# A change to a kernel

A Trainium2 kernel in raw Bass. Each change is traced through the code before it is run; then its result is given, and at the end why.

## The inputs

From the reference program:

~~~python
kernel_name = 'mk_sandwich_d1_jaxref_r8_91a45b'
~~~

The reference program's inputs, by name, type and shape:

~~~text
L0_attn_hidden_states: float32 [4, 512, 512]
L0_attn_q_codes: int32 [512, 4096]
L0_attn_q_scales: float32 [4, 4096]
L0_attn_k_codes: int32 [512, 1024]
L0_attn_k_scales: float32 [4, 1024]
L0_attn_v_codes: int32 [512, 1024]
L0_attn_v_scales: float32 [4, 1024]
L0_attn_o_codes: int32 [4096, 512]
L0_attn_o_scales: float32 [32, 512]
L0_ffn_gate_w: int32 [1376, 512]
L0_ffn_gate_s: float32 [1376]
L0_ffn_up_w: int32 [1376, 512]
L0_ffn_up_s: float32 [1376]
L0_ffn_down_w: int32 [512, 1376]
L0_ffn_down_s: float32 [512]
~~~

## The kernel

This version passes the check below. Parts that the changes do not touch are left out, as marked.

~~~python
import math
from contextlib import ExitStack
import concourse.bass as bass
from concourse import mybir
F32 = mybir.dt.float32
F16 = mybir.dt.float16
I32 = mybir.dt.int32
ALU = mybir.AluOpType
ACT = mybir.ActivationFunctionType
AX = mybir.AxisListType.X
P = 128
NB, S, D = 4, 512, 512
NH, NKV, HD = 32, 8, 128
GS = 128
HG = NH // NKV
KT = D // P
TT = S // P
NT = NB * TT
UNITS = NKV * NB
QW, KW = HG * HD, HD
GW = QW + 2 * KW
DFF = 1376
FT = -(-DFF // P)
FLAST = DFF - (FT - 1) * P
EPS = 1e-5
X_UP = 16.0
W_UP = 1024.0
P_UP = 4096.0
O_UP = 16.0
H_DOWN = 1.0 / 16.0
QK_UP = 16.0
SCORE_SCALE = float(HD) ** -0.5 / (QK_UP * QK_UP)
MASKED = 2.0 ** 30
NO_MINIMUM = 3.0e38
EXP_UP = math.log(P_UP)
GROUPS = ((3,), (2,), (1, 0))
ORDER = (3, 2, 1, 0)
NG = len(GROUPS)
DONE = (1, 2, 4)
S_AT = {3: (0, 0), 2: (1, 0), 1: (2, 0), 0: (2, 256)}
P_AT = {3: 0, 2: 512, 1: 896, 0: 1152}
PW = 1280
BLOCKS = PW // P
RING = 4
FULL = (("K",), ("Q0", "Q1"), ("Q2", "V"), ("Q3",))
LAST = (("Y0",), ("Y1",), ("Y2", "X0"), ("Y3", "X1"))
START = ("K", "Q0", "Q1", "Q2", "V", "Q3")
ROPED = tuple(piece for piece in START if piece != "V")
def slot_sequence(pieces):
    return ("O0", "O1", "O2") + pieces + ("O3",)
def sequence(slots):
    return tuple(x for pieces in slots for x in slot_sequence(pieces))
ENTRIES = len(sequence(FULL))
def place(slots, h, name):
    return sum(len(slot_sequence(p)) for p in slots[:h]) + slot_sequence(slots[h]).index(name)
def bank_of(U_parity, e):
    return (ENTRIES * U_parity + e) % RING
def pieces_before(U):
    return len(START) * (U + 1)
def outs_before(U):
    return HG * KT * U - 3 * KT
def made(U, r, h, slots):
    return [(U + 1, 1 - r, piece, bank_of(r, place(slots, h, piece)), pieces_before(U) + START.index(piece) + 1)
            for piece in slots[h] if piece[0] in "KVQ"]
def made_before(U, r, h, slots):
    return made(U, r, h - 1, slots) if h else made(U - 1, 1 - r, HG - 1, FULL)
def rope_index(V, piece):
    return len(ROPED) * V + ROPED.index(piece)
ROPE_BUF = {"K": 0, "Q0": 1, "Q1": 2, "Q2": 0, "Q3": 1}
BUF_USERS = {buf: tuple(piece for piece in ROPED if ROPE_BUF[piece] == buf) for buf in range(3)}
def swaps_landed(V, piece):
    users = BUF_USERS[ROPE_BUF[piece]]
    return 32 * (len(users) * V + users.index(piece) + 1)
def buffer_before(V, piece):
    users = BUF_USERS[ROPE_BUF[piece]]
    at = users.index(piece)
    return rope_index(V, users[at - 1]) + 1 if at else rope_index(V - 1, users[-1]) + 1
def after(eng, sem, value):
    if isinstance(value, int) and value <= 0:
        return
    eng.wait_ge(sem, value)
def flat(ap):
    return ap.rearrange("p a w -> p (a w)")
def layer(nc, x, w_codes, w_scales, o_codes, o_scales,
          gate_t, gate_s, up_t, up_s, down_t, down_s, cos_t, sin_t, ident_in, mask_in, out):
    ctx = ExitStack()
    with ctx:
        def sem(name):
            return ctx.enter_context(nc.semaphore(name))
        def psum(name, shape):
            return ctx.enter_context(nc.psum_tensor(name, shape, F32))
        def sb(name, shape, dt, where=ctx):
            return where.enter_context(nc.sbuf_tensor(name, shape, dt))
        ps_s = psum("ps_s", [P, 3, 512])
        ps_o = psum("ps_o", [P, 512])
# ... lines 96 to 229 left out
        def rows_of(t):
            return y[:, t // TT, :, (t % TT) * P:(t % TT + 1) * P]
        def w_product(n):
            return prob[:, n % 2, 0:GW] if isinstance(n, int) and n < KT else w_scale[:, n % 2, :]
        block = ctx.enter_context(nc.Block())
        @block.sync
        def _(sp):
            def load_x(b):
                sp.dma_start(xs[:, b * TT:(b + 1) * TT, :],
                             x[b].rearrange("(t p) d -> p t d", p=P)).then_inc(x_in[b], 16)
            def load_w(n, buf):
                if isinstance(n, int) and n < KT + 2:
                    after(sp, w_prod, n - 1)
                else:
                    sp.wait_ge(w_lod, n - 1)
                sp.sem_inc(sp_passed)
# ... lines 246 to 252 left out
            def load_o(m):
                after(sp, o_cent, m)
                sp.sem_inc(sp_passed)
                H = m & (NH - 1)
                sp.dma_start(o_code[:, :], o_codes[bass.ds(H * P, P), :]).then_inc(o_in, 16)
            def swap_halves(V, vpar, piece):
                buf = ROPE_BUF[piece]
                after(sp, rot_sum, buffer_before(V, piece))
                sp.sem_inc(sp_passed)
                sp.wait_ge(other_done, rope_index(V, piece) + 1)
                sp.sem_inc(sp_passed)
                sp.dma_start(swap[0:64, buf, :], other[64:128, buf, :]).then_inc(swap_in[buf], 16)
                sp.dma_start(swap[64:128, buf, :], other[0:64, buf, :]).then_inc(swap_in[buf], 16)
            def turn_p_hi(n, hp):
                after(sp, oq_ps, n - 1)
                sp.sem_inc(sp_passed)
                sp.wait_ge(p_hid, n + 1)
                sp.sem_inc(sp_passed)
                sp.dma_start_transpose(pt_hi[:, hp, :, :], p_hi[:, :]).then_inc(pt_hi_in, 16)
            def turn_p_lo(n, hp):
                sp.wait_ge(p_lod, n + 1)
                sp.sem_inc(sp_passed)
                sp.dma_start_transpose(pt_lo[:, hp, :, :], p_lo[:, :]).then_inc(pt_lo_in, 16)
            def turn_o(n, hp):
                after(sp, o_ps, (n - 1) * KT)
                sp.sem_inc(sp_passed)
                sp.wait_ge(oq_lod, n + 1)
                sp.sem_inc(sp_passed)
                sp.dma_start_transpose(ot[:, hp, :, :], flat(o_parts[:, :, :])).then_inc(ot_in, 16)
# ... lines 282 to 298 left out
            load_w(4, 0)
            swap_halves(0, 0, "Q0")
            load_w(5, 1)
            swap_halves(0, 0, "Q1")
            swap_halves(0, 0, "Q2")
            for t, src in ((gate_f, gate_s), (up_f, up_s)):
                sp.dma_start(t[:, :], src).then_inc(sc_in, 16)
            def load_res(t):
                after(sp, m_res, t - 1)
                sp.dma_start(xres[:, t % 2, :], x[t // TT, (t % TT) * P:(t % TT + 1) * P, :]).then_inc(res_in[t % 2], 16)
            def unit(U, r, slots=FULL, first=False, more=True, last=False):
                for h in range(HG):
                    n = U * HG + h
                    if first and h == 0:
                        swap_halves(0, 0, "Q3")
                    else:
                        for V, vpar, piece, bank, taken in made_before(U, r, h, slots):
                            if piece != "V":
                                swap_halves(V, vpar, piece)
                    turn_p_hi(n, h % 2)
                    turn_p_lo(n, h % 2)
                    if not (first and h < 2):
                        turn_o(n - 2, h % 2)
                    if first:
                        load_o(h + 1)
                    elif h == 1 and not last:
                        load_o(U + HG)
                    if h == 1 and more:
                        load_w(U + 6, r)
                    if last:
                        if h == 0:
                            sp.wait_ge(rot_sum, len(ROPED) * UNITS)
                        load_res(h)
            unit(0, 0, first=True)
            unit(1, 1)
            with sp.Fori(1, UNITS // 2 - 1) as p:
                for r in range(2):
                    unit(2 * p + r, r)
            unit(UNITS - 2, 0, more=False)
            unit(UNITS - 1, 1, slots=LAST, more=False, last=True)
            turn_o(UNITS * HG - 2, 0)
            turn_o(UNITS * HG - 1, 1)
# ... lines 341 to 352 left out
        def _(pool):
# ... lines 354 to 356 left out
            def rstd_batch(b):
                pool.wait_ge(ln_ve, b + 1)
                pool.tensor_tensor(rstd[:, :], ve[:, :], minus_half[:, :], ALU.pow).then_inc(ln_rstd, 1)
            def rope_add(V, vpar, piece, taken):
                buf = ROPE_BUF[piece]
                pool.wait_ge(piece_dve, taken)
                pool.sem_inc(pool_passed)
                pool.wait_ge(swap_in[buf], swaps_landed(V, piece))
                pool.sem_inc(pool_passed)
                pool.tensor_tensor(rot[:, buf, :], rot[:, buf, :], swap[:, buf, :], ALU.add).then_inc(rot_sum, 1)
            def rope_low(V, vpar, piece):
                buf = ROPE_BUF[piece]
                hi, lo = (k_hi[:, vpar, :], k_lo[:, vpar, :]) if piece == "K" else \
                    (q_hi[:, int(piece[1]), :], q_lo[:, int(piece[1]), :])
                pool.wait_ge(rot_hi, rope_index(V, piece) + 1)
                pool.sem_inc(pool_passed)
                pool.tensor_tensor(lo, rot[:, buf, :], hi, ALU.subtract).then_inc(rot_lo, 1)
            def p_low(n, hp):
                after(pool, pt_lo_in, 16 * n)
                pool.sem_inc(pool_passed)
                pool.wait_ge(p_hid, n + 1)
                pool.sem_inc(pool_passed)
                pool.tensor_tensor(p_lo[:, :], prob[:, hp, :], p_hi[:, :], ALU.subtract).then_inc(p_lod, 1)
            def o_low(n):
                after(pool, ot_in, 16 * n)
                pool.sem_inc(pool_passed)
                pool.wait_ge(oq_hid, n + 1)
                pool.sem_inc(pool_passed)
                pool.tensor_tensor(o_lo, o_f[:, :], o_hi, ALU.subtract).then_inc(oq_lod, 1)
            def start_rope(piece):
                rope_add(0, 0, piece, START.index(piece) + 1)
            for b in range(NB):
                pool.memset(y[:, b, :, :], 0.0).then_inc(y_zero, 1)
            rstd_batch(0)
            rstd_batch(1)
            start_rope("K")
            rstd_batch(2)
            rope_low(0, 0, "K")
            start_rope("Q0")
            rstd_batch(3)
            rope_low(0, 0, "Q0")
            start_rope("Q1")
            rope_low(0, 0, "Q1")
            start_rope("Q2")
            rope_low(0, 0, "Q2")
            def power(q):
                pool.wait_ge(m_ve, q + 1)
                pool.tensor_tensor(rstd[:, q % 4:q % 4 + 1], ve[:, q % 4:q % 4 + 1], minus_half[:, 0:1],
                                   ALU.pow).then_inc(m_rstd, 1)
            def unit(U, r, slots, last=False, first=False):
                for h in range(HG):
                    n = U * HG + h
                    p_low(n, h % 2)
                    if not (first and h < 2):
                        o_low(n - 2)
                    if first and h == 0:
                        start_rope("Q3")
                        rope_low(0, 0, "Q3")
                    else:
                        roped = [x for x in made_before(U, r, h, slots) if x[2] != "V"]
                        for V, vpar, piece, bank, taken in roped:
                            rope_add(V, vpar, piece, taken)
                        for V, vpar, piece, bank, taken in roped:
                            rope_low(V, vpar, piece)
                    if last and h:
                        power(2 * h - 1)
                    if last:
                        power(2 * h)
            unit(0, 0, FULL, first=True)
            unit(1, 1, FULL)
            pool.wait_ge(xt_lo, NT)
            pool.dma_start(gate_w[:, :, :], gate_t.rearrange("(k p) f -> p k f", p=P)).then_inc(ffn_in, 16)
            pool.dma_start(up_w[:, :, :], up_t.rearrange("(k p) f -> p k f", p=P)).then_inc(ffn_in, 16)
            with pool.Fori(1, UNITS // 2 - 1) as p:
                for r in range(2):
                    unit(2 * p + r, r, FULL)
            unit(UNITS - 2, 0, FULL)
            unit(UNITS - 1, 1, LAST, last=True)
            o_low(UNITS * HG - 2)
            power(2 * TT - 1)
            o_low(UNITS * HG - 1)
            full = (FT - 1) * P
            pool.wait_ge(oq_ps, UNITS * HG)
            pool.dma_start(down_w[:, 0:FT - 1, :], down_t[0:full, :].rearrange("(k p) f -> p k f", p=P)).then_inc(down_in, 16)
            pool.dma_start(down_w[0:FLAST, FT - 1, :], down_t[full:DFF, :]).then_inc(down_in, 16)
            for q in range(2 * TT, 3 * NT):
                power(q)
        @block.scalar
        def _(act):
            def w_high(n):
                act.wait_ge(w_prod, n + 1)
                act.activation(flat(w_hi[:, bass.ds(n & (2 * KT - 1), 1), :]), w_product(n), ACT.Copy,
                               scale=W_UP).then_inc(w_hid, 1)
            def o_centre(m):
                act.wait_ge(o_in, 16 * (m + 1))
                act.activation(flat(wo[:, bass.ds(m & (2 * HG - 1), 1), :]), o_code[:, :], ACT.Copy,
                               bias=-8.0).then_inc(o_cent, 1)
            def xt_high(b):
                for t in range(b * TT, (b + 1) * TT):
                    act.wait_ge(xt_ps, t + 1)
                    act.activation(x_hi[:, :, t * P:(t + 1) * P],
                                   row_bank[t % 3].rearrange("p (k c) -> p k c", k=KT),
                                   ACT.Copy, scale=X_UP).then_inc(xt_hi, 1)
            def rope_high(V, vpar, piece):
                buf = ROPE_BUF[piece]
                if piece == "K":
                    dst = k_hi[:, vpar, :]
                    after(act, s_ps, (V - 1) * HG * NG)
                else:
                    dst = q_hi[:, int(piece[1]), :]
                    after(act, s_ps, ((V - 1) * HG + int(piece[1]) + 1) * NG)
                act.wait_ge(rot_sum, rope_index(V, piece) + 1)
                act.activation(dst, rot[:, buf, :], ACT.Copy).then_inc(rot_hi, 1)
            def v_high(V, vpar, bank, taken):
                act.wait_ge(piece_ps, taken)
                after(act, oq_ps, (V - 1) * HG)
                act.activation(v_hi[:, vpar, :], ps_p[:, bank, :], ACT.Copy,
                               scale=O_UP / (X_UP * W_UP)).then_inc(v_hid, 1)
            def exps(n, hp, g):
                for i in GROUPS[g]:
                    a, w = P_AT[i], (i + 1) * P
                    act.wait_ge(bias_done, n * NG + g + 1)
                    act.activation(prob[:, hp, a:a + w], prob[:, hp, a:a + w], ACT.Exp,
                                   bias=exp_bias[:, hp, i:i + 1], scale=-1.0,
                                   accum_out=exp_sum[:, hp, i:i + 1]).then_inc(exp_done, 1)
            def p_high(n, hp):
                after(act, pt_hi_in, 16 * n)
                after(act, p_lod, n)
                act.wait_ge(exp_done, (n + 1) * TT)
                act.activation(p_hi[:, :], prob[:, hp, :], ACT.Copy).then_inc(p_hid, 1)
            def o_norm(n, h):
                act.wait_ge(oq_ps, n + 1)
                act.wait_ge(inv_done, n + 1)
                after(act, oq_lod, n)
                for i in range(TT):
                    act.activation(o_f[:, i * P:(i + 1) * P], ps_o[:, i * P:(i + 1) * P], ACT.Copy,
                                   scale=inv_sum[:, h, i:i + 1]).then_inc(oq_norm, 1)
                after(act, ot_in, 16 * n)
                act.wait_ge(oq_norm, (n + 1) * TT)
                act.activation(o_hi, o_f[:, :], ACT.Copy).then_inc(oq_hid, 1)
            def rows_out(t, bank):
                act.wait_ge(y_ps, t + 1)
                act.activation(rows_of(t), bank.rearrange("p (k c) -> p k c", k=KT), ACT.Copy).then_inc(y_read, 1)
            def xn_high(t, bank):
                act.wait_ge(m_xt, t + 1)
                act.activation(x_hi[:, :, t * P:(t + 1) * P], bank.rearrange("p (k c) -> p k c", k=KT),
                               ACT.Copy, scale=X_UP).then_inc(m_xhi, 1)
            w_high(0)
            xt_high(0)
            for n in range(1, KT):
                w_high(n)
            xt_high(1)
            rope_high(0, 0, "K")
            xt_high(2)
            act.wait_ge(table_in, 64)
            act.mul(mask[:, S - P:], mask[:, S - P:], -MASKED).then_inc(mask_set, 1)
            act.mul(wo_scale[:, :, :], wo_scale[:, :, :], 1.0 / O_UP).then_inc(sc_cv, 1)
            rope_high(0, 0, "Q0")
            o_centre(0)
            v_high(0, 0, START.index("V") % 2, START.index("V") + 1)
            rope_high(0, 0, "Q1")
            xt_high(3)
            rope_high(0, 0, "Q2")
            w_high(4)
            for g in range(NG):
                exps(0, 0, g)
            p_high(0, 0)
            def ffn_scales():
                act.wait_ge(sc_in, 32)
                act.mul(gate_f[:, :], gate_f[:, :], 1.0 / X_UP).then_inc(sc_cv, 1)
                act.mul(up_f[:, :], up_f[:, :], H_DOWN / X_UP).then_inc(sc_cv, 1)
            def unit(U, r, slots, last=False, first=False):
                for h in range(HG):
                    n = U * HG + h
                    if first and h:
                        o_centre(h)
                    if not (first and h < 2):
                        o_norm(n - 2, (h - 2) % HG)
                    if h == 3 and not last:
                        after(act, o_ps, outs_before(U) + 4)
                        o_centre(U + HG)
                    if h == 2 and not last:
                        act.wait_ge(piece_ps, pieces_before(U))
                        w_high(U + 5)
                    more = not (last and h == HG - 1)
                    if more:
                        exps(n + 1, (h + 1) % 2, 0)
                        exps(n + 1, (h + 1) % 2, 1)
                    if first and h == 0:
                        rope_high(0, 0, "Q3")
                    else:
                        for V, vpar, piece, bank, taken in made_before(U, r, h, slots):
                            if piece != "V":
                                rope_high(V, vpar, piece)
                    if more:
                        exps(n + 1, (h + 1) % 2, 2)
                        p_high(n + 1, (h + 1) % 2)
                    for V, vpar, piece, bank, taken in made(U, r, h, slots):
                        if piece == "V":
                            v_high(V, vpar, bank, taken)
                    for piece in slots[h]:
                        if piece[0] in "XY":
                            (xn_high if piece[0] == "X" else rows_out)(
                                int(piece[1]), ps_p[:, bank_of(r, place(slots, h, piece)), :])
            unit(0, 0, FULL, first=True)
            unit(1, 1, FULL)
            with act.Fori(1, UNITS // 2 - 1) as p:
                for r in range(2):
                    unit(2 * p + r, r, FULL)
            ffn_scales()
            unit(UNITS - 2, 0, FULL)
            unit(UNITS - 1, 1, LAST, last=True)
            o_norm(UNITS * HG - 2, HG - 2)
            o_norm(UNITS * HG - 1, HG - 1)
            xn_high(TT - 2, ps_p[:, 0, :])
            xn_high(TT - 1, ps_p[:, 1, :])
            act.wait_ge(sc_in, 48)
            act.mul(down_f[:, :], down_f[:, :], 1.0 / H_DOWN).then_inc(sc_cv, 1)
            act.wait_ge(sc_cv, 4)
            def hidden_high(c, f):
                j = c * FT + f
                rows = P if f < FT - 1 else FLAST
                act.wait_ge(hid_done, j + 1)
                after(act, d_ps, c * TT)
                act.activation(h_hi[0:rows, f, :], hid[0:rows, j % 2, :], ACT.Copy).then_inc(h_hid, 1)
            for c in range(NB):
                for f in range(FT):
                    j = c * FT + f
                    rows = P if f < FT - 1 else FLAST
                    if c + 1 < NB and f in (0, 2, 4, 6):
                        rows_out((c + 1) * TT + f // 2, turn_bank[0])
                    if c + 1 < NB and f in (4, 6, 8, 10):
                        xn_high((c + 1) * TT + (f - 4) // 2, turn_bank[1])
                    act.wait_ge(g_ps, j + 1)
                    after(act, hid_done, j - 1)
                    act.activation(silu[0:rows, j % 2, :], gu_bank[2 * (j % 2)][0:rows, :], ACT.Silu,
                                   scale=gate_f[0:rows, f:f + 1]).then_inc(silu_done, 1)
                    if f:
                        hidden_high(c, f - 1)
                hidden_high(c, FT - 1)
        @block.tensor
        def _(pe):
            pe.wait_ge(const_in, 16)
            def xt(b):
                for t in range(b * TT, (b + 1) * TT):
                    pe.wait_ge(ln_done, t + 1)
                    after(pe, xt_lo, t - 2)
                    for k in range(KT):
                        mm = pe.transpose(row_bank[t % 3][:, k * P:(k + 1) * P], xs[:, t, k * P:(k + 1) * P], ident[:, :])
                    mm.then_inc(xt_ps, 1)
            def by_half(weights):
                return weights.rearrange("p (g k) w -> p g k w", g=2)
            def project(V, batch, piece, bank):
                a = QW if piece == "K" else int(piece[1]) * HD
                half = (V >> 2) & 1
                x0 = batch * S
                for k in range(KT):
                    if isinstance(V, int) and V == 0:
                        pe.wait_ge(w_lod, k + 1)
                    wh, wl = (flat(by_half(part)[:, bass.ds(half, 1), k, a:a + HD]) for part in (w_hi, w_lo))
                    xh, xl = x_hi[:, k, x0:x0 + S], x_lo[:, k, x0:x0 + S]
                    pe.matmul(ps_p[:, bank, :], wh, xh, start=(k == 0), stop=False)
                    pe.matmul(ps_p[:, bank, :], wh, xl, start=False, stop=False)
                    mm = pe.matmul(ps_p[:, bank, :], wl, xh, start=False, stop=(k == KT - 1))
                mm.then_inc(piece_ps, 1)
            def project_v(V, batch, bank):
                half = (V >> 2) & 1
                x0 = batch * S
                a = QW + KW
                for k in range(KT):
                    wh, wl = (flat(by_half(part)[:, bass.ds(half, 1), k, a:a + HD]) for part in (w_hi, w_lo))
                    for i in range(TT):
                        o = ps_p[:, bank, i * HD:(i + 1) * HD]
                        xh, xl = (part[:, k, x0 + i * P:x0 + (i + 1) * P] for part in (x_hi, x_lo))
                        pe.matmul(o, xh, wh, start=(k == 0 and i == 0), stop=False)
                        pe.matmul(o, xh, wl, start=False, stop=False)
                        mm = pe.matmul(o, xl, wh, start=False, stop=(k == KT - 1 and i == TT - 1))
                mm.then_inc(piece_ps, 1)
            def output(U, h, hp, nt, bank):
                w = flat(by_half(wo)[:, bass.ds((U >> 2) & 1, 1), h, nt * P:(nt + 1) * P])
                pe.matmul(ps_p[:, bank, :], w, flat(ot[:, hp, 0:TT, :]), start=True, stop=False)
                pe.matmul(ps_p[:, bank, :], w, flat(ot[:, hp, TT:2 * TT, :]), start=False, stop=True).then_inc(o_ps, 1)
            def scores(n, U, upar, h, g):
                if g == 0:
                    pe.wait_ge(rot_lo, rope_index(U, f"Q{h}") + 1)
                    after(pe, low_done, n * TT)
                for i in GROUPS[g]:
                    bank, col = S_AT[i]
                    w = (i + 1) * P
                    o = ps_s[:, bank, col:col + w]
                    qh, ql = q_hi[:, h, i * P:(i + 1) * P], q_lo[:, h, i * P:(i + 1) * P]
                    pe.matmul(o, qh, k_hi[:, upar, 0:w], start=True, stop=False)
                    pe.matmul(o, qh, k_lo[:, upar, 0:w], start=False, stop=False)
                    mm = pe.matmul(o, ql, k_hi[:, upar, 0:w], start=False, stop=True)
                mm.then_inc(s_ps, 1)
            def attend(n, upar, hp, v_taken):
                after(pe, oq_norm, n * TT)
                pe.wait_ge(pt_hi_in, 16 * (n + 1))
                pe.wait_ge(pt_lo_in, 16 * (n + 1))
                pe.wait_ge(piece_dve, v_taken)
                for i in ORDER:
                    o = ps_o[:, i * P:(i + 1) * P]
                    for j in range(i + 1):
                        vh, vl = v_hi[:, upar, j * HD:(j + 1) * HD], v_lo[:, upar, j * HD:(j + 1) * HD]
                        ph, pl = (part[:, hp, P_AT[i] // P + j, :] for part in (pt_hi, pt_lo))
                        pe.matmul(o, ph, vh, start=(i == ORDER[0] and j == 0), stop=False)
                        pe.matmul(o, ph, vl, start=False, stop=False)
                        mm = pe.matmul(o, pl, vh, start=False, stop=(i == ORDER[-1]))
                mm.then_inc(oq_ps, 1)
            def turn_y(t, bank):
                for k in range(KT):
                    mm = pe.transpose(bank[:, k * P:(k + 1) * P],
                                      y[:, t // TT, k, (t % TT) * P:(t % TT + 1) * P], ident[:, :])
                mm.then_inc(y_ps, 1)
            def turn_xn(t, bank):
                pe.wait_ge(m_xn, t + 1)
                for k in range(KT):
                    mm = pe.transpose(bank[:, k * P:(k + 1) * P], xn[:, t % 2, k * P:(k + 1) * P], ident[:, :])
                mm.then_inc(m_xt, 1)
            def start_piece(j):
                after(pe, piece_dve, j - 1)
                if j == 0:
                    pe.wait_ge(xt_lo, TT)
                (project_v(0, 0, j % 2) if START[j] == "V" else project(0, 0, START[j], j % 2))
            xt(0)
            start_piece(0)
# ... lines 683 to 687 left out
            start_piece(4)
            for g in range(NG):
                scores(0, 0, 0, 0, g)
            xt(3)
            start_piece(5)
            def unit(U, b, slots, last=False, first=False):
                r = b % 2
                names = sequence(slots)
                idle = place(slots, 3, "O0") if first else 0
                def bank_free(e):
                    if first and e < RING + idle:
                        skipped = [x for x, name in enumerate(names[:idle]) if name[0] == "O"]
                        used = [x for x in range(e) if x not in skipped and bank_of(r, x) == bank_of(r, e)]
                        pe.wait_ge(piece_dve, len(START) + sum(q[0] in "KVQ" for q in names[:used[-1] + 1]) if used
                                   else len(START))
                        return
                    back = e - RING
                    ahead = names[back] if back >= 0 else sequence(FULL)[back]
                    if back < 0:
                        tail = sequence(FULL)[back + 1:] if back < -1 else ()
                        outs = outs_before(U) - sum(q[0] == "O" for q in tail)
                        pieces = pieces_before(U) - sum(q[0] in "KVQ" for q in tail)
                    else:
                        outs = outs_before(U) + sum(q[0] == "O" for q in names[:back + 1])
                        pieces = pieces_before(U) + sum(q[0] in "KVQ" for q in names[:back + 1])
                    if ahead[0] == "O":
                        after(pe, o_add, outs)
                    elif ahead[0] == "Y":
                        pe.wait_ge(y_read, int(ahead[1]) + 1)
                    elif ahead[0] == "X":
                        pe.wait_ge(m_xlo, int(ahead[1]) + 1)
                    else:
                        pe.wait_ge(piece_dve, pieces)
                def out_tile(n, h, nt):
                    if first and h < 3:
                        return
                    e = place(slots, h, f"O{nt}")
                    bank_free(e)
                    if nt == 0:
                        pe.wait_ge(ot_in, 16 * (n - 2))
                    if h < 3:
                        output(U - 1, h + 1, (h + 1) % 2, nt, bank_of(r, e))
                    else:
                        if first:
                            pe.wait_ge(o_cent, 1)
                        elif b == 0 and nt == 0:
                            pe.wait_ge(o_cent, U + HG)
                        output(U, 0, 0, nt, bank_of(r, e))
                for h in range(HG):
                    n = U * HG + h
                    more = not (last and h == HG - 1)
                    nxt = (n + 1, U, r, h + 1) if h < HG - 1 else (n + 1, U + 1, (r + 1) % 2, 0)
                    if h > 1:
                        attend(n - 2, r, h % 2, pieces_before(U - 1) + START.index("V") + 1)
                    elif not first:
                        attend(n - 2, 1 - r, h % 2, pieces_before(U - 2) + START.index("V") + 1)
                    if more:
                        scores(*nxt, 0)
                    out_tile(n, h, 0)
                    if more:
                        scores(*nxt, 1)
                    out_tile(n, h, 1)
                    if more:
                        scores(*nxt, 2)
                    out_tile(n, h, 2)
                    for piece in slots[h]:
                        e = place(slots, h, piece)
                        if first and h == 0:
                            pe.wait_ge(xt_lo, NT)
                        bank_free(e)
                        bank = ps_p[:, bank_of(r, e), :]
                        if piece[0] == "Y":
                            turn_y(int(piece[1]), bank)
                        elif piece[0] == "X":
                            turn_xn(int(piece[1]), bank)
                        else:
                            if b == NB - 1 and piece == START[0]:
                                pe.wait_ge(w_lod, U + 5)
                            if piece == "V":
                                project_v(U + 1, (b + 1) % NB, bank_of(r, e))
                            else:
                                project(U + 1, (b + 1) % NB, piece, bank_of(r, e))
                    out_tile(n, h, 3)
            unit(0, 0, FULL, first=True)
            unit(1, 1, FULL)
            with pe.Fori(0, UNITS // NB - 1) as p:
                for i in range(NB):
                    unit(NB * p + 2 + i, (2 + i) % NB, FULL)
            unit(UNITS - 2, NB - 2, FULL)
            unit(UNITS - 1, NB - 1, LAST, last=True)
            outs = outs_before(UNITS) + 3 * KT
            def last_output(h, nt, bank):
                if nt == 0:
                    pe.wait_ge(ot_in, 16 * ((UNITS - 1) * HG + h + 1))
                output(UNITS - 1, h, h % 2, nt, bank)
            attend(UNITS * HG - 2, (UNITS - 1) % 2, 0, 0)
            pe.wait_ge(m_xlo, 2)
            pe.wait_ge(y_read, TT)
            pe.wait_ge(o_add, outs - 3 * KT)
            for nt in range(KT):
                last_output(1, nt, nt)
            attend(UNITS * HG - 1, (UNITS - 1) % 2, 1, 0)
            pe.wait_ge(o_add, outs - 3 * KT + 1)
            turn_xn(TT - 2, ps_p[:, 0, :])
            pe.wait_ge(o_add, outs - 3 * KT + 2)
            turn_xn(TT - 1, ps_p[:, 1, :])
            for nt in range(KT):
                pe.wait_ge(o_add, outs - 2 * KT)
                if nt == 2:
                    pe.wait_ge(m_xlo, TT)
                last_output(2, nt, (nt + 2) % RING)
            for nt in range(KT):
                pe.wait_ge(o_add, outs - 2 * KT + nt + 1)
                last_output(3, nt, (nt + 2) % RING)
            pe.wait_ge(oq_norm, UNITS * HG * TT)
            pe.wait_ge(ffn_in, 32)
            for c in range(NB):
                for f in range(FT):
                    j = c * FT + f
                    rows = P if f < FT - 1 else FLAST
                    if f == 0:
                        pe.wait_ge(m_xlo, (c + 1) * TT)
                    if c + 1 < NB and f in (0, 2, 4, 6):
                        t = (c + 1) * TT + f // 2
                        pe.wait_ge(y_read, t)
                        if t == TT:
                            pe.wait_ge(o_add, outs)
                        turn_y(t, turn_bank[0])
# ... lines 816 to 828 left out
                for i in range(TT):
# ... lines 830 to 833 left out
                    for f in range(FT):
                        rows = P if f < FT - 1 else FLAST
                        w = down_w[0:rows, f, :]
                        if i == 0:
# ... lines 838 to 843 left out
        def _(dve):
            def w_low(n):
                dve.wait_ge(w_hid, n + 1)
                at = bass.ds(n & (2 * KT - 1), 1)
                dve.scalar_tensor_tensor(flat(w_lo[:, at, :]), w_product(n), W_UP, flat(w_hi[:, at, :]),
                                         ALU.mult, ALU.subtract).then_inc(w_lod, 1)
            def dequant(n, buf):
                dve.wait_ge(w_in[buf], 32 * ((n >> 1) + 1))
                if isinstance(n, int) and n < KT:
                    after(dve, w_lod, n - 1)
                dve.sem_inc(dve_passed)
                dve.scalar_tensor_tensor(w_product(n), w_code[:, buf, :], -8.0, w_scale[:, buf, :],
                                         ALU.add, ALU.mult).then_inc(w_prod, 1)
            def norm_stats(b):
                for i in range(TT):
                    dve.wait_ge(x_in[b], 16) if b else dve.wait_ge(x0_in[i], 16)
                    dve.bn_stats(stats[:, i, :], xs[:, b * TT + i, :]).then_inc(ln_stat, 1)
                for i in range(TT):
                    dve.wait_ge(ln_stat, 2 * TT * b + TT)
                    dve.bn_aggr(mv[:, i, :], stats[:, i, :]).then_inc(ln_stat, 1)
                dve.wait_ge(ln_stat, 2 * TT * (b + 1))
                dve.tensor_scalar(ve[:, :], mv[:, :, 1], EPS, None, ALU.add).then_inc(ln_ve, 1)
            def norm_rows(b):
                dve.wait_ge(ln_rstd, b + 1)
                for i in range(TT):
                    t = b * TT + i
                    dve.tensor_scalar(xs[:, t, :], xs[:, t, :], mv[:, i, 0:1], rstd[:, i:i + 1],
                                      ALU.subtract, ALU.mult).then_inc(ln_done, 1)
            def xt_low(b):
                for t in range(b * TT, (b + 1) * TT):
                    dve.wait_ge(xt_hi, t + 1)
                    dve.scalar_tensor_tensor(x_lo[:, :, t * P:(t + 1) * P],
                                             row_bank[t % 3].rearrange("p (k c) -> p k c", k=KT), X_UP,
                                             x_hi[:, :, t * P:(t + 1) * P], ALU.mult, ALU.subtract).then_inc(xt_lo, 1)
            def take(V, vpar, piece, bank, taken):
                if piece == "V":
                    dve.wait_ge(v_hid, V + 1)
                    dve.sem_inc(dve_passed)
                    dve.scalar_tensor_tensor(v_lo[:, vpar, :], ps_p[:, bank, :], O_UP / (X_UP * W_UP),
                                             v_hi[:, vpar, :], ALU.mult, ALU.subtract).then_inc(piece_dve, 1)
                else:
                    buf = ROPE_BUF[piece]
                    dve.wait_ge(piece_ps, taken)
                    dve.sem_inc(dve_passed)
                    after(dve, swap_in[buf], swaps_landed(V, piece) - 32)
                    dve.sem_inc(dve_passed)
                    dve.tensor_tensor(other[:, buf, :], ps_p[:, bank, :], sin[:, :], ALU.mult).then_inc(other_done, 1)
                    after(dve, rot_lo, buffer_before(V, piece))
                    dve.sem_inc(dve_passed)
                    dve.tensor_tensor(rot[:, buf, :], ps_p[:, bank, :], cos[:, :], ALU.mult).then_inc(piece_dve, 1)
            def start_piece(j):
                if j == 0:
                    dve.wait_ge(table_in, 64)
                take(0, 0, START[j], j % 2, j + 1)
            def add_output(U, b, h, nt, bank, n):
                dve.wait_ge(o_ps, n + 1)
                tile = y[:, b, nt, :]
                scale = wo_scale[:, bass.ds(((U >> 2) & (NKV - 1)) * HG + h, 1), nt]
                dve.scalar_tensor_tensor(tile, ps_p[:, bank, :], scale, tile, ALU.mult, ALU.add).then_inc(o_add, 1)
            def lows(n, hp, g):
                if g == 0:
                    after(dve, p_lod, n - 1)
                    dve.sem_inc(dve_passed)
                dve.wait_ge(s_ps, n * NG + g + 1)
                dve.sem_inc(dve_passed)
                for i in GROUPS[g]:
                    bank, col = S_AT[i]
                    w = (i + 1) * P
                    dve.tensor_tensor_reduce(prob[:, hp, P_AT[i]:P_AT[i] + w], ps_s[:, bank, col:col + w],
                                             mask[:, S - w:], -SCORE_SCALE, NO_MINIMUM, ALU.add, ALU.min,
                                             accum_out=low[:, hp, i:i + 1]).then_inc(low_done, 1)
            def bias(n, hp, g):
                first, count = min(GROUPS[g]), len(GROUPS[g])
                dve.wait_ge(low_done, n * TT + DONE[g])
                dve.sem_inc(dve_passed)
                dve.tensor_scalar(exp_bias[:, hp, first:first + count], low[:, hp, first:first + count], EXP_UP, None,
                                  ALU.add).then_inc(bias_done, 1)
            def invert(n, h):
                dve.wait_ge(exp_done, (n + 1) * TT)
                dve.reciprocal(inv_sum[:, h, :], exp_sum[:, h % 2, :]).then_inc(inv_done, 1)
# ... lines 924 to 950 left out
            dve.wait_ge(mask_set, 1)
            for g in range(NG):
                lows(0, 0, g)
                bias(0, 0, g)
# ... lines 955 to 958 left out
            def link(ins):
                step[0] += 1
                ins.then_inc(m_step, 1)
                dve.wait_ge(m_step, step[0])
            def statistics(source):
                q = asked[0] % 4
                asked[0] += 1
                link(dve.bn_stats(stats[:, q, :], source))
                link(dve.bn_aggr(mv[:, q, :], stats[:, q, :]))
                dve.tensor_scalar(ve[:, q:q + 1], mv[:, q, 1:2], EPS, None, ALU.add).then_inc(m_ve, 1)
            def newest():
                dve.wait_ge(m_rstd, asked[0])
                return (asked[0] - 1) % 4
            def rows_first(t):
                dve.wait_ge(y_read, t + 1)
                statistics(rows_of(t))
            def rows_add(t):
                q = newest()
                link(dve.tensor_scalar(rows_of(t), rows_of(t), mv[:, q, 0:1], rstd[:, q:q + 1],
                                       ALU.subtract, ALU.mult))
                dve.wait_ge(res_in[t % 2], 16 * (t // 2 + 1))
                dve.tensor_tensor(rows_of(t), rows_of(t), xres[:, t % 2, :].rearrange("p (k c) -> p k c", k=KT),
                                  ALU.add).then_inc(m_res, 1)
                dve.wait_ge(m_res, t + 1)
                statistics(rows_of(t))
            def to_xn(t):
                q = newest()
                if t == 0:
                    dve.wait_ge(rot_lo, len(ROPED) * UNITS)
                after(dve, m_xt, t - 1)
                dve.tensor_scalar(xn[:, t % 2, :].rearrange("p (k c) -> p k c", k=KT), rows_of(t), mv[:, q, 0:1],
                                  rstd[:, q:q + 1], ALU.subtract, ALU.mult).then_inc(m_xn, 1)
            def xn_low(t, bank):
                dve.wait_ge(m_xhi, t + 1)
                dve.scalar_tensor_tensor(x_lo[:, :, t * P:(t + 1) * P], bank.rearrange("p (k c) -> p k c", k=KT), X_UP,
                                         x_hi[:, :, t * P:(t + 1) * P], ALU.mult, ALU.subtract).then_inc(m_xlo, 1)
            def add_last(h, nt, bank):
                add_output(UNITS - 1, NB - 1, h, nt, bank, outs_before(UNITS) + (h - 1) * KT + nt)
            def unit(U, b, slots, last=False, first=False):
                r = b % 2
                def out_tile(h, nt):
                    bank = bank_of(r, place(slots, h, f"O{nt}"))
                    before = outs_before(U) + h * KT + nt
                    if h > 2:
                        add_output(U, b, 0, nt, bank, before)
                    elif not first:
                        add_output(U - 1, (b - 1) % NB, h + 1, nt, bank, before)
                for h in range(HG):
                    n = U * HG + h
                    hp = (h + 1) % 2
                    more = not (last and h == HG - 1)
                    for g in range(NG):
                        if more:
                            lows(n + 1, hp, g)
                            bias(n + 1, hp, g)
                        out_tile(h, g)
                    invert(n, h)
                    if last and h:
                        rows_add(h - 1)
                    for piece in slots[h]:
                        if piece[0] == "X":
                            xn_low(int(piece[1]), ps_p[:, bank_of(r, place(slots, h, piece)), :])
                    for V, vpar, piece, bank, taken in made(U, r, h, slots):
                        if piece != "V":
                            take(V, vpar, piece, bank, taken)
                    out_tile(h, 3)
                    for V, vpar, piece, bank, taken in made(U, r, h, slots):
                        if piece == "V":
                            take(V, vpar, piece, bank, taken)
                    if h == 1 and not last:
                        dequant(U + 5, 1 - r)
                    if h == 3 and not last:
                        w_low(U + 5)
                    if last and h:
                        to_xn(h - 1)
                    if last:
                        rows_first(h)
            unit(0, 0, FULL, first=True)
            unit(1, 1, FULL)
            with dve.Fori(0, UNITS // NB - 1) as p:
                for i in range(NB):
                    unit(NB * p + 2 + i, (2 + i) % NB, FULL)
            unit(UNITS - 2, NB - 2, FULL)
            unit(UNITS - 1, NB - 1, LAST, last=True)
            def hidden_low(c, f):
                j = c * FT + f
                rows = P if f < FT - 1 else FLAST
                dve.wait_ge(h_hid, j + 1)
                dve.tensor_tensor(h_lo[0:rows, f, :], hid[0:rows, j % 2, :], h_hi[0:rows, f, :],
                                  ALU.subtract).then_inc(h_lod, 1)
            rows_add(TT - 1)
            for nt in range(KT):
                add_last(1, nt, nt)
            to_xn(TT - 1)
            xn_low(TT - 2, ps_p[:, 0, :])
            xn_low(TT - 1, ps_p[:, 1, :])
            for h in (2, 3):
                for nt in range(KT):
                    add_last(h, nt, (nt + 2) % RING)
            dve.wait_ge(sc_cv, 4)
            def finish(t):
                i = t % TT
                q = newest()
                link(dve.tensor_scalar(z[:, i, :], z[:, i, :], mv[:, q, 0:1], rstd[:, q:q + 1],
                                       ALU.subtract, ALU.mult))
                zi = z[:, i, :].rearrange("p (k c) -> p k c", k=KT)
                dve.tensor_tensor(zi, zi, rows_of(t), ALU.add).then_inc(out_rdy, 1)
            for c in range(NB):
                for f in range(FT):
                    j = c * FT + f
                    rows = P if f < FT - 1 else FLAST
                    if c + 1 < NB and f in (4, 6, 8, 10):
                        xn_low((c + 1) * TT + (f - 4) // 2, turn_bank[1])
                    dve.wait_ge(silu_done, j + 1)
# ... lines 1073 to 1096 left out
def rope_tables():
    import numpy as np
    f32 = np.float32
    inv = f32(1.0) / f32(10000.0) ** (np.arange(0, HD, 2, dtype=f32) / f32(HD))
    angle = np.arange(S, dtype=f32)[:, None] * inv[None, :]
    up = f32(QK_UP / (X_UP * W_UP))
    cos, sin = np.cos(angle).T * up, np.sin(angle).T * up
    return np.concatenate([cos, cos]).astype(f32), np.concatenate([sin, -sin]).astype(f32)
def halves(a):
    import numpy as np
    r, c = a.shape
    return np.ascontiguousarray(a.reshape(r, c // HD, HD // 2, 2).transpose(0, 1, 3, 2).reshape(r, c))
def by_group(*arrays):
    import numpy as np
    return np.concatenate([a.reshape(a.shape[0], NKV, -1).transpose(1, 0, 2) for a in arrays], axis=2)
def by_partition(scales):
    import numpy as np
    return np.pad(scales, (0, FT * P - DFF)).reshape(FT, P).T
def kernel(**inputs):
    import numpy as np
# ... lines 1117 to 1134 left out
    args = [nc.dram_tensor(k, v.shape, mybir.dt.from_np(v.dtype), kind="ExternalInput").ap() for k, v in arrays.items()]
    out = nc.dram_tensor("out", (NB, S, D), F32, kind="ExternalOutput").ap()
    layer(nc, *args, out)
    return run_bass_kernel_spmd(nc, [arrays], core_ids=[0]).results[0]["out"]
~~~

## The check

Each version is built for the chip and then run in the instruction-level simulator with its race detector on. The run must end, and the outputs must be finite and agree with the reference within bounds. A version can fail by a data race, a semaphore race, a deadlock, NaN or inf, wrong values, a read of memory that it has not written, or a refusal by the build. The simulator fills memory that was never written with NaN and refuses most reads of bytes that still belong to an earlier tile.

## Change 1, to the kernel above

~~~diff
--- before.py
+++ after.py
@@ -42,12 +42,12 @@
 PW = 1280
 BLOCKS = PW // P
 RING = 4
-FULL = (("K",), ("Q0", "Q1"), ("Q2", "V"), ("Q3",))
+FULL = (("K",), ("Q0", "Q1"), ("V", "Q2"), ("Q3",))
 LAST = (("Y0",), ("Y1",), ("Y2", "X0"), ("Y3", "X1"))
-START = ("K", "Q0", "Q1", "Q2", "V", "Q3")
+START = ("K", "Q0", "Q1", "V", "Q2", "Q3")
 ROPED = tuple(piece for piece in START if piece != "V")
 def slot_sequence(pieces):
-    return ("O0", "O1", "O2") + pieces + ("O3",)
+    return pieces + ("O0", "O1", "O2", "O3")
 def sequence(slots):
     return tuple(x for pieces in slots for x in slot_sequence(pieces))
 ENTRIES = len(sequence(FULL))
@@ -407,15 +407,17 @@
                 for h in range(HG):
                     n = U * HG + h
                     p_low(n, h % 2)
+                    roped = [x for x in made_before(U, r, h, slots) if x[2] != "V"]
+                    if first and h == 0:
+                        start_rope("Q3")
+                    else:
+                        for V, vpar, piece, bank, taken in roped:
+                            rope_add(V, vpar, piece, taken)
                     if not (first and h < 2):
                         o_low(n - 2)
                     if first and h == 0:
-                        start_rope("Q3")
                         rope_low(0, 0, "Q3")
                     else:
-                        roped = [x for x in made_before(U, r, h, slots) if x[2] != "V"]
-                        for V, vpar, piece, bank, taken in roped:
-                            rope_add(V, vpar, piece, taken)
                         for V, vpar, piece, bank, taken in roped:
                             rope_low(V, vpar, piece)
                     if last and h:
@@ -507,13 +509,13 @@
                 w_high(n)
             xt_high(1)
             rope_high(0, 0, "K")
+            v_high(0, 0, START.index("V") % 2, START.index("V") + 1)
             xt_high(2)
             act.wait_ge(table_in, 64)
             act.mul(mask[:, S - P:], mask[:, S - P:], -MASKED).then_inc(mask_set, 1)
             act.mul(wo_scale[:, :, :], wo_scale[:, :, :], 1.0 / O_UP).then_inc(sc_cv, 1)
             rope_high(0, 0, "Q0")
             o_centre(0)
-            v_high(0, 0, START.index("V") % 2, START.index("V") + 1)
             rope_high(0, 0, "Q1")
             xt_high(3)
             rope_high(0, 0, "Q2")
@@ -548,12 +550,12 @@
                         for V, vpar, piece, bank, taken in made_before(U, r, h, slots):
                             if piece != "V":
                                 rope_high(V, vpar, piece)
+                    for V, vpar, piece, bank, taken in made(U, r, h, slots):
+                        if piece == "V":
+                            v_high(V, vpar, bank, taken)
                     if more:
                         exps(n + 1, (h + 1) % 2, 2)
                         p_high(n + 1, (h + 1) % 2)
-                    for V, vpar, piece, bank, taken in made(U, r, h, slots):
-                        if piece == "V":
-                            v_high(V, vpar, bank, taken)
                     for piece in slots[h]:
                         if piece[0] in "XY":
                             (xn_high if piece[0] == "X" else rows_out)(
@@ -742,14 +744,8 @@
                     elif not first:
                         attend(n - 2, 1 - r, h % 2, pieces_before(U - 2) + START.index("V") + 1)
                     if more:
-                        scores(*nxt, 0)
-                    out_tile(n, h, 0)
-                    if more:
-                        scores(*nxt, 1)
-                    out_tile(n, h, 1)
-                    if more:
-                        scores(*nxt, 2)
-                    out_tile(n, h, 2)
+                        for g in range(NG):
+                            scores(*nxt, g)
                     for piece in slots[h]:
                         e = place(slots, h, piece)
                         if first and h == 0:
@@ -767,7 +763,8 @@
                                 project_v(U + 1, (b + 1) % NB, bank_of(r, e))
                             else:
                                 project(U + 1, (b + 1) % NB, piece, bank_of(r, e))
-                    out_tile(n, h, 3)
+                    for nt in range(KT):
+                        out_tile(n, h, nt)
             unit(0, 0, FULL, first=True)
             unit(1, 1, FULL)
             with pe.Fori(0, UNITS // NB - 1) as p:
@@ -1011,7 +1008,6 @@
                         if more:
                             lows(n + 1, hp, g)
                             bias(n + 1, hp, g)
-                        out_tile(h, g)
                     invert(n, h)
                     if last and h:
                         rows_add(h - 1)
@@ -1019,12 +1015,9 @@
                         if piece[0] == "X":
                             xn_low(int(piece[1]), ps_p[:, bank_of(r, place(slots, h, piece)), :])
                     for V, vpar, piece, bank, taken in made(U, r, h, slots):
-                        if piece != "V":
-                            take(V, vpar, piece, bank, taken)
-                    out_tile(h, 3)
-                    for V, vpar, piece, bank, taken in made(U, r, h, slots):
-                        if piece == "V":
-                            take(V, vpar, piece, bank, taken)
+                        take(V, vpar, piece, bank, taken)
+                    for nt in range(KT):
+                        out_tile(h, nt)
                     if h == 1 and not last:
                         dequant(U + 5, 1 - r)
                     if h == 3 and not last:
~~~

### Trace

1. The hunks in order.
 - Constants: `FULL` slot 2 becomes `("V","Q2")`, `START` puts V at 3 and Q2 at 4, and `slot_sequence` puts pieces before O0..O3. This changes `ps_p` banks and the `piece_ps`/`piece_dve` counts.
 - Pool unit: `rope_add` moves before `o_low`.
 - ACT start: `v_high` moves before `xt_high(2)`.
 - ACT unit: `v_high` moves before `exps(...,2)`.
 - PE unit: all scores, then pieces, then four outputs.
 - DVE unit: all lows, invert, takes in slot order, then four output adds.

2. Names and counts. `ROPED` stays K,Q0,Q1,Q2,Q3, so `rope_index`, `swaps_landed` and `buffer_before` keep their values. `made` gives counts 1,2,3,4,5,6 for K,Q0,Q1,V,Q2,Q3, the order of PE projections and of DVE takes. `attend` uses `START.index("V") + 1` = 4, the new V count. `ENTRIES` stays 22; 44 is a multiple of 4, so bank parity still closes. Positions in FULL are K 0, O 1-4, Q0 5, Q1 6, O 7-10, V 11, Q2 12, O 13-16, Q3 17, O 18-21.

3. Does `bank_free` survive in the first unit, where `idle` moves to 18 and now covers Q3? Skipping filters names beginning with "O", so Q3 still counts. K at e=0 (bank 0) and Q0 at e=5 (bank 1) have no earlier user, so they wait 6. Q1 at 6 is bank 2 and V at 11 is bank 3; both wait 6. `pe.wait_ge(xt_lo, NT)` precedes them, covering row-bank readers. Q2 at 12 reuses K's bank and waits 7. Q3 at 17 reuses Q0's and waits 8. O0..O3 at 18..21 are banks 2,3,0,1 and wait 9,10,11,12: Q1, V, Q2 and Q3 taken. Every bank has its previous reader awaited.

4. A middle unit. At U=1, e=0 has back=-4, the previous O0: outs = 4-3 = 1. The add for that tile is the first `o_add`, correct. O3 at e=4 reuses K's bank and waits `pieces_before(1)+1` = 13, which DVE's `take` of K gives before its adds. At h=2, V at 11 waits for O0 of h=1, and O2 at 15 waits for V taken. DVE's `before = outs_before(U) + h * KT + nt` still equals PE's output order. Correct.

5. Can moving `v_high` up in the ACT unit lock? It waits for this unit's V in `piece_ps`. PE reaches V after `attend(n-2)` and three scores. Scores need `low_done` for heads through n, and `rot_lo` of Q3, roped at h=0. `exps` g=2 of head n+1 is not needed by any of these. DVE blocks in `take` of V only after lows and biases of head n+1 and `invert(n)`, whose exps ran in the previous ACT step. V overwrite waits `after(act, oq_ps, (V - 1) * HG)`, passed since `attend(n-2)` precedes it. No cycle.

6. Pool's new order. `rope_add` waits `piece_dve` and `swap_in`. SP's swaps come first in step h, after `turn_o(n-3)`, whose `oq_lod` comes from Pool's previous step. SP's `turn_o(n-2)` needs this step's `o_low`, but stands after the swaps. `p_low(n)` needs `pt_lo_in` 16n, from SP's previous step. `rot` reuse: Q2 in buffer 0 waits `rot_lo` of K, lowered at h=1; Q3 in buffer 1 waits Q0, lowered at h=2. Ordered.

7. Scores bunched: `after(pe, low_done, n * TT)` at g=0 covers every earlier reader of the three `ps_s` banks, so groups 1 and 2 need no further wait. `ot` reuse: output of head n-3 runs at step n after `ot_in` 16(n-2). `turn_o(n-2)` waits `o_ps` (n-3)*4, outputs through head n-4, issued at step n-1. Closed.

8. Last unit. Positions: Y0 0, Y1 5, Y2 10, X0 11, Y3 16, X1 17. Does X0, now before O0 of h=2, starve? `turn_xn(0)` waits `m_xn` 1 from `to_xn(0)` at the end of DVE h=1, which needs `power(1)` in Pool h=1. `power(0)` needs `rows_first(0)`, which needs ACT `rows_out(0)` at the end of h=0, with Y0 issued early by PE. ACT's `p_high(125)` needs `p_low(124)`, Pool's first act at h=0. X1 needs `m_xn` 2 from h=2 by the same chain with `power(3)`. The order `rows_add(h - 1)`, `to_xn(h - 1)`, `rows_first(h)` keeps `asked` in step. The tail waits `m_xlo` 2, `y_read` 4 and all in-unit adds before reusing banks 0..3. It ends.

9. The start. V is j=3, bank 1, and `v_high` uses `3 % 2` = 1 and `piece_ps` 4. Q2 is j=4, bank 0, after `piece_dve` 3. Q3 is bank 1 after `piece_dve` 4, so V has been read. Pool's Q2 waits 5. `take` of Q2 waits `rot_lo` 1, K's low part, for which `rope_high(0,0,"K")` precedes `v_high`. Banks and counts hold.

10. Does `v_high` before `xt_high(2)` lock ACT against PE? `start_piece(3)` waits only `piece_dve` 2. `xt(2)` at t=11 waits `xt_lo` 9, which needs `xt_high` of t=8 behind `v_high`. If `xt(2)` precedes `start_piece(3)` on PE, the two wait for ever; if it follows, ACT gets its piece. PE's order there, and DVE's `xt_low(2)` against `start_piece(1)`, are left out. Conversely, if DVE runs `xt_low(2)` after its take of V, the move is what prevents a cycle. The printed lines show no cycle; this place stays open.

11. Weighing. Steady state, first unit and last unit close by explicit waits, and no fault is established. The riskiest new access is ACT's early read of V's bank at start, ordered by `act.wait_ge(piece_ps, taken)`; its one residual danger is a startup deadlock through the unprinted `xt(2)` position. Bank reuse under the new positions closes on `bank_free`. The forecast is a pass, with deadlock as the main alternative.

Verdict before the run: it passes the check (chance of passing: 66 in 100).

### Result

The version passed the check. It also gave the right result on a Trainium2 chip.

## Why change 1 passed

A near version deadlocked:

~~~text
DeadlockException: Deadlock detected!
simulate(): machine quiescent with 10 timeline(s) still parked — deadlock:
  Core 0: PE waits for DVE, DVE waits for PE.
  The program has branches, so an instruction said to be still to come may never run.
  Core 0: PE is stuck at I-3664 (Matmult, kernel.py:639): piece_dve (Sem142) is 16 and must be >= 17. DVE I-9329 (TensorScalarPtr, kernel.py:879) would add 1, but comes 2 instructions after I-9326, where DVE is stuck; 31 more instructions would add to it.
[cut]
~~~

From that version to this one:

~~~diff
--- before.py
+++ after.py
@@ -43,7 +43,7 @@
 BLOCKS = PW // P
 RING = 4
-FULL = (("K",), ("Q0", "Q1"), ("Q2", "V"), ("Q3",))
+FULL = (("K",), ("Q0", "Q1"), ("V", "Q2"), ("Q3",))
 LAST = (("Y0",), ("Y1",), ("Y2", "X0"), ("Y3", "X1"))
-START = ("K", "Q0", "Q1", "Q2", "V", "Q3")
+START = ("K", "Q0", "Q1", "V", "Q2", "Q3")
 ROPED = tuple(piece for piece in START if piece != "V")
 def slot_sequence(pieces):
@@ -510,4 +510,5 @@
             xt_high(1)
             rope_high(0, 0, "K")
+            v_high(0, 0, START.index("V") % 2, START.index("V") + 1)
             xt_high(2)
             act.wait_ge(table_in, 64)
@@ -516,5 +517,4 @@
             rope_high(0, 0, "Q0")
             o_centre(0)
-            v_high(0, 0, START.index("V") % 2, START.index("V") + 1)
             rope_high(0, 0, "Q1")
             xt_high(3)
@@ -551,10 +551,10 @@
                             if piece != "V":
                                 rope_high(V, vpar, piece)
+                    for V, vpar, piece, bank, taken in made(U, r, h, slots):
+                        if piece == "V":
+                            v_high(V, vpar, bank, taken)
                     if more:
                         exps(n + 1, (h + 1) % 2, 2)
                         p_high(n + 1, (h + 1) % 2)
-                    for V, vpar, piece, bank, taken in made(U, r, h, slots):
-                        if piece == "V":
-                            v_high(V, vpar, bank, taken)
                     for piece in slots[h]:
                         if piece[0] in "XY":
@@ -1016,11 +1016,7 @@
                             xn_low(int(piece[1]), ps_p[:, bank_of(r, place(slots, h, piece)), :])
                     for V, vpar, piece, bank, taken in made(U, r, h, slots):
-                        if piece != "V":
-                            take(V, vpar, piece, bank, taken)
+                        take(V, vpar, piece, bank, taken)
                     for nt in range(KT):
                         out_tile(h, nt)
-                    for V, vpar, piece, bank, taken in made(U, r, h, slots):
-                        if piece == "V":
-                            take(V, vpar, piece, bank, taken)
                     if h == 1 and not last:
                         dequant(U + 5, 1 - r)
~~~

The easiest place to break is the third slot of a unit, where outputs reuse banks that pieces have just filled. With `pieces + ("O0", "O1", "O2", "O3")`, V is entry 11, Q2 is 12 and the outputs are 13 to 16. Entry 15 (O2) takes V's bank and entry 16 (O3) takes Q2's, because `back = e - RING`. In `bank_free` PE therefore waits on `piece_dve` before those outputs. DVE must then take both pieces before it waits on `o_ps` for them. The loop `take(V, vpar, piece, bank, taken)` stands above `for nt in range(KT): out_tile(h, nt)`, so it does.

The near version had Q2 at 11 and V at 12, and took V after all four `out_tile` calls. In unit 1 `pieces_before(1)` is 12, so Q2 makes 16 and V makes 17. PE at O3 needs 17. DVE is likely stuck in the add of that O3, whose `o_ps` PE has not issued, with the V take two instructions later. That matches `piece_dve` 16 and must be >= 17.

The rule comes from the code's waits. In the kernel before the change O3 was also entry 16, but entry 12 was O1, so a late V take was harmless. Keeping the new V-first order with the late take would not mend it: in unit 1 the take of Q2 would bring `piece_dve` to 16 and let O2 overwrite V's bank before V is taken, and O3 would still need 17; not run.

The trace in hindsight. The forecast was right. Step 4 came nearest: "O2 at 15 waits for V taken" names the exact wait. It states that the take precedes the adds only for K, and step 5 adds the ACT side, so the V take's place above `out_tile` in DVE, listed in step 1 ("takes in slot order, then four output adds"), was never named as what closes that wait.

Step 11 ranked the startup read of V's bank as the riskiest, while the near version broke in the steady state. Step 10 rested on left-out lines of PE and DVE. Its doubt is settled: the startup ends, so PE does not hold `start_piece(3)` behind the last transpose of `xt(2)`.

To carry over. When a change moves pieces and outputs around a bank ring, list for each output the entry RING places back, and check that the consuming engine reads that entry before it waits for that output.
